# A change to a kernel

A Trainium2 kernel in raw Bass. Each change is traced through the code before it is run; then its result is given, and at the end why.

## The inputs

From the reference program:

~~~python
kernel_name = 'mk_seq_preln_d4_jaxref_r8_6b16f7'
~~~

The reference program's inputs, by name, type and shape:

~~~text
L0_attn_x: float32 [8, 512, 128]
L0_attn_Wq: float32 [128, 128]
L0_attn_Wk: float32 [128, 64]
L0_attn_Wv: float32 [128, 64]
L0_attn_memory: float32 [64, 64]
L0_attn_memory_norm: float32 [64]
L0_attn_memory_weight: float32 [1]
L0_ffn_gate_v: float32 [8, 128]
L0_ffn_gate_g: float32 [8]
L0_ffn_gate_b: float32 [8]
L0_ffn_w1_v: float32 [8, 512, 128]
L0_ffn_w1_g: float32 [8, 512]
L0_ffn_b1: float32 [8, 512]
L0_ffn_w2_v: float32 [8, 128, 512]
L0_ffn_w2_g: float32 [8, 128]
L0_ffn_b2: float32 [8, 128]
L1_attn_qK: float32 [128, 128]
L1_attn_qV: float32 [128, 128]
L1_attn_kK: float32 [128, 128]
L1_attn_kV: float32 [128, 128]
L1_attn_vK: float32 [128, 128]
L1_attn_vV: float32 [128, 128]
L1_attn_pK: float32 [128, 128]
L1_attn_pV: float32 [128, 128]
L1_attn_fK: float32 [512, 128]
L1_attn_fV: float32 [512, 128]
L1_ffn_Wg: float32 [128, 6]
L1_ffn_bg: float32 [6]
L1_ffn_W1: float32 [6, 128, 256]
L1_ffn_b1: float32 [6, 256]
L1_ffn_W2: float32 [6, 256, 128]
L1_ffn_b2: float32 [6, 128]
L2_attn_fw_in_w: float32 [512, 128]
L2_attn_fw_conv_w: float32 [256, 1, 4]
L2_attn_fw_conv_b: float32 [256]
L2_attn_fw_xproj_w: float32 [40, 256]
L2_attn_fw_dt_w: float32 [256, 8]
L2_attn_fw_dt_b: float32 [256]
L2_attn_fw_Alog: float32 [256, 16]
L2_attn_fw_Dp: float32 [256]
L2_attn_fw_out_w: float32 [128, 256]
L2_attn_bw_in_w: float32 [512, 128]
L2_attn_bw_conv_w: float32 [256, 1, 4]
L2_attn_bw_conv_b: float32 [256]
L2_attn_bw_xproj_w: float32 [40, 256]
L2_attn_bw_dt_w: float32 [256, 8]
L2_attn_bw_dt_b: float32 [256]
L2_attn_bw_Alog: float32 [256, 16]
L2_attn_bw_Dp: float32 [256]
L2_attn_bw_out_w: float32 [128, 256]
L2_attn_proj_w: float32 [128, 256]
L2_attn_proj_b: float32 [128]
L2_attn_ln_w: float32 [128]
L2_attn_ln_b: float32 [128]
L2_ffn_gate_W: float32 [128, 8]
L2_ffn_W1: float32 [8, 128, 64]
L2_ffn_b1: float32 [8, 64]
L2_ffn_W2: float32 [8, 64, 128]
L2_ffn_b2: float32 [8, 128]
L2_ffn_Ws1: float32 [128, 64]
L2_ffn_bs1: float32 [64]
L2_ffn_Ws2: float32 [64, 128]
L2_ffn_bs2: float32 [128]
L2_ffn_route_scale: float32 []
L3_attn_Wq: float32 [128, 128]
L3_attn_Wk: float32 [128, 128]
L3_attn_Wv: float32 [128, 128]
L3_ffn_gate_w: float32 [16, 128]
L3_ffn_expert_bias: float32 [16]
L3_ffn_w_gate: float32 [16, 128, 128]
L3_ffn_w_up: float32 [16, 128, 128]
L3_ffn_w_down: float32 [16, 128, 128]
L3_ffn_shared_gate_w: float32 [128, 128]
L3_ffn_shared_up_w: float32 [128, 128]
L3_ffn_shared_down_w: float32 [128, 128]
~~~

## The kernel

This version passes the check below. Parts that the changes do not touch are left out, as marked.

~~~python
from contextlib import ExitStack
import concourse.bass as bass
from concourse import mybir
F32 = mybir.dt.float32
BF16 = mybir.dt.bfloat16
ALU = mybir.AluOpType
ACT = mybir.ActivationFunctionType
AX = mybir.AxisListType
P = 128
NB = 8
L = 512
T = NB * L
NT = T // P
TC = L // P
D = 128
# ... lines 16 to 23 left out
    def __init__(self, eng, sem, base=0):
        self.eng, self.sem, self.value = eng, sem, base
# ... lines 26 to 33 left out
    S.pending, S.clears, S.n_cleared = [], [], len(clears)
# ... lines 35 to 73 left out
def layer_norm(nc, S, src, dst, finish=None):
# ... lines 75 to 77 left out
    S.pending, S.clears, S.primes = [], [], []
# ... lines 79 to 81 left out
    with ExitStack() as ctx:
# ... lines 83 to 90 left out
        mean = ctx.enter_context(nc.psum_tensor(f"ln_mean{call}", [P, 4, L], F32))
        spread = mean
# ... lines 93 to 105 left out
        def _(pe):
# ... lines 107 to 122 left out
            with pe.Fori(0, NB // 2 - 2) as i:
# ... lines 124 to 131 left out
            for c in range(NB):
                pe.wait_ge(S.ln_normed, base + c + 1)
                for t in range(TC):
                    last = nc.tensor.matmul(spread[:, c % 4, t * P:(t + 1) * P], S.sel[:, c * TC + t, :],
# ... lines 136 to 138 left out
        def _(dve):
            for sem, count in primes:
                dve.sem_inc(sem, count)
            with dve.Fori(0, NB) as c:
# ... lines 143 to 147 left out
            nc.vector.tensor_scalar(v[:, :], var[:, :], EPS, None, ALU.add)
# ... lines 149 to 151 left out
            chain(nc.vector.tensor_scalar(v[:, :], v[:, :], -0.5, 1.5, ALU.mult, ALU.add))
# ... lines 153 to 162 left out
            with dve.Fori(0, NB) as c:
                dve.wait_ge(S.ln_spread, base + c + 1)
                nc.vector.tensor_tensor(dst[:, chunk(c)], dst[:, chunk(c)], slot(spread, c, 4),
# ... lines 166 to 170 left out
        def _(act):
            with act.Fori(0, NB // 2) as i:
# ... lines 173 to 185 left out
def gates(nc, S, f, h):
    E, EG, K, kind = f.E, f.EG, f.K, f.kind
    with ExitStack() as ctx:
# ... lines 189 to 207 left out
        def wide(col):
            return col[:, :].rearrange("p (t o) -> p t o", o=1).to_broadcast([P, NT, E])
        def rows(vec):
            return vec.rearrange("p (o e) -> p o e", o=1).to_broadcast([P, NT, E])
# ... lines 212 to 229 left out
        def _(act):
# ... lines 231 to 236 left out
            for c in range(NB):
                act.wait_ge(f.turned_done, c + 1)
                nc.scalar.activation(f.gates_b[:, c * L:(c + 1) * L],
                                     turned[:, c % 2, :, :].rearrange("p t n -> p (t n)"),
                                     ACT.Copy).then_inc(f.turned_copied, 1)
# ... lines 242 to 245 left out
        def _(dve):
# ... lines 247 to 251 left out
            if kind in ("mask", "softmax"):
                step(nc.vector.tensor_tensor(key[:, :, :], logits[:, :, :], rows(f.router_bias), ALU.add))
# ... lines 254 to 256 left out
            else:
                dve.wait_ge(f.score_done, 1)
                step(nc.vector.tensor_tensor(key[:, :, :], score[:, :, :], rows(f.router_bias), ALU.add))
            for e in range(E):
                for lo, hi, op in ((0, e, ALU.is_ge), (e + 1, E, ALU.is_gt)):
                    if hi > lo:
                        last = nc.vector.tensor_tensor(beats[:, :, e, lo:hi], key[:, :, lo:hi],
                                                       key[:, :, e:e + 1].to_broadcast([P, NT, hi - lo]), op)
            step(last)
            step(nc.vector.tensor_reduce(rank[:, :, :], beats[:, :, :, :], AX.X, ALU.add))
            if kind == "mask":
                step(nc.vector.tensor_scalar(gate[:, :, 0:E], rank[:, :, :], float(K), None, ALU.is_lt))
            else:
# ... lines 270 to 278 left out
                step(nc.vector.tensor_reduce(total[:, :], picked[:, :, :], AX.X, ALU.add))
# ... lines 280 to 297 left out
def experts(nc, S, f, h):
    U, R, LAG = len(f.units), 4, 2
# ... lines 300 to 308 left out
    with ExitStack() as ctx:
        hid = ctx.enter_context(nc.psum_tensor(f"{f.name}_hid", [P, 4, L], F32))
        spread = ctx.enter_context(nc.psum_tensor(f"{f.name}_spread", [P, 2, L], F32))
# ... lines 312 to 321 left out
        free = f.multiplied if gated else f.activated
        @block.tensor
        def _(pe):
            with pe.Fori(0, NB) as c:
                for step in range(U + LAG):
# ... lines 327 to 343 left out
                    if step < U and groups[group_of[step]][0] == step:
                        g = group_of[step]
                        pe.wait_ge(f.scaled, U * c + prior_group(g))
                        nc.tensor.matmul(spread[:, g % 2, :], f.units[step].gate, f.gates_b[:, chunk(c)],
# ... lines 348 to 352 left out
        def _(act):
            with act.Fori(0, NB) as c:
# ... lines 355 to 362 left out
        def _(dve):
            def scale(c, u):
# ... lines 365 to 367 left out
                if gated:
                    dve.wait_ge(f.multiplied, U * c + U + u + 1)
# ... lines 370 to 372 left out
                nc.vector.tensor_tensor(s[:, u % R, :], (m if gated else a)[:, u % R, :], spread[:, g % 2, :],
                                        ALU.mult).then_inc(f.scaled, 1)
            with dve.Fori(0, NB) as c:
                for u in range(U):
                    if gated:
                        dve.wait_ge(f.activated, U * c + U + u + 1)
                        nc.vector.tensor_tensor(m[:, u % R, :], a[:, u % R, :], hid[:, 2 * (u % 2) + 1, :],
                                                ALU.mult).then_inc(f.multiplied, 1)
# ... lines 381 to 390 left out
                nc.vector.tensor_tensor(S.x[:, chunk(c)], S.x[:, chunk(c)], y[:, :], ALU.add).then_inc(f.added, 1)
def normalise_weights(nc, S, f):
    E, HT = f.E, 4
    with ExitStack() as ctx:
# ... lines 395 to 431 left out
        def _(dve):
# ... lines 433 to 442 left out
            nc.vector.tensor_tensor(w2, w2, norm2[:, :].rearrange("p (e o d) -> p e o d", e=E, o=1)
                                    .to_broadcast([P, E, HT, D]), ALU.mult).then_inc(f.prep_done, 1)
# ... lines 445 to 463 left out
    s, sem = State(), S.sem
# ... lines 465 to 487 left out
    S.at = s
    S.setup_primes += [(s.maxed, 3), (s.exp_done, 2), (s.pv_done, 2), (s.evacuated, 2)]
def attend(nc, S, a):
# ... lines 491 to 493 left out
    with ExitStack() as ctx:
# ... lines 495 to 526 left out
        def steps(eng, body):
            body(0, True, False, 0)
            body(1, True, True, 1)
            with eng.Fori(1, NB // 2) as i:
# ... lines 531 to 541 left out
        def _(sp):
# ... lines 543 to 589 left out
            with sp.Fori(1, NB // 2 - 1) as i:
# ... lines 591 to 742 left out
        def _(act):
# ... lines 744 to 750 left out
            def evacuate(bb, g):
# ... lines 752 to 754 left out
                nc.scalar.activation(pv_sb[g % 2][:, :], pv[:, :], ACT.Copy).then_inc(s.evacuated, 1)
# ... lines 756 to 805 left out
    s, sem = State(), S.sem
# ... lines 807 to 813 left out
    S.pj = s
    S.setup_primes += [(s.copied, 3), (s.q_parts, 2), (s.k_parts, 2), (s.stored[0], STORES), (s.stored[1], STORES)]
def layer0_project(nc, S, inp, a):
    s, sem = S.pj, S.sem
# ... lines 818 to 822 left out
    with ExitStack() as ctx:
# ... lines 824 to 840 left out
        def _(sp):
# ... lines 842 to 850 left out
            with sp.Fori(0, NB // 2) as i:
# ... lines 852 to 866 left out
        def _(pe):
# ... lines 868 to 890 left out
            with pe.Fori(0, NB // 2 - 1) as i:
# ... lines 892 to 896 left out
        def _(act):
            act.wait_ge(loaded, 16 * 8)
            nc.scalar.activation(S.w_mem[:, :], S.w_mem[:, :], ACT.Sigmoid).then_inc(prepared, 1)
            with act.Fori(0, NB // 2) as i:
                for k in range(2):
# ... lines 902 to 904 left out
                    nc.scalar.activation(qf[k][:, :], q_ps[:, :], ACT.Copy).then_inc(s.copied, 1)
                    act.wait_ge(s.projected, 3 * c + 2)
                    act.wait_ge(s.k_parts, c + 1)
                    nc.scalar.activation(kf[k][:, :], k_ps[0:KV, :], ACT.Copy).then_inc(s.copied, 1)
                    act.wait_ge(s.projected, 3 * c + 3)
                    act.wait_ge(s.stored[k], STORES // 2 * (c - k) + STORES)
                    nc.scalar.activation(vf[k][:, :, :], v_ps[:, :, 0:KV], ACT.Copy).then_inc(s.copied, 1)
# ... lines 912 to 914 left out
        def _(pool):
            with pool.Fori(0, NB // 2) as i:
# ... lines 917 to 928 left out
        def _(dve):
# ... lines 930 to 937 left out
            nc.vector.tensor_scalar(S.w_dot[:, :], S.w_mem[:, :], -1.0, 1.0, ALU.mult, ALU.add)
# ... lines 939 to 947 left out
            def elu(c, base):
                chain = Chain(dve, s.q_step, base)
                dve.wait_ge(expd, c + 1)
                chain(nc.vector.tensor_scalar(sg[:, :], e[:, :], -1.0, 1.0, ALU.mult, ALU.add))
                chain(nc.vector.reciprocal(sg[:, :], sg[:, :]))
                chain(nc.vector.tensor_tensor(sg[:, :], e[:, :], sg[:, :], ALU.mult))
                nc.vector.scalar_tensor_tensor(out=sg[:, :], in0=sg[:, :], scalar=2.0, in1=high[:, :],
                                               op0=ALU.mult, op1=ALU.add).then_inc(sigma, 1)
            def merge(c, base):
# ... lines 957 to 960 left out
                nc.vector.scalar_tensor_tensor(out=S.x[:, chunk(c)], in0=inv[:, :], scalar=S.w_mem[:, 0:1],
                                               in1=S.x[:, chunk(c)], op0=ALU.mult, op1=ALU.add).then_inc(merged, 1)
# ... lines 963 to 969 left out
            with dve.Fori(0, NB // 2 - 1) as i:
# ... lines 971 to 973 left out
def combine(nc, S, a, dst, weight=None):
    sem, nm = S.sem, a.name
    den_loaded, inverse, picked = sem(f"{nm}_den_loaded"), sem(f"{nm}_inverse"), sem(f"{nm}_picked")
    num_loaded = [sem(f"{nm}_num_loaded{k}") for k in range(4)]
    spread, multiplied = sem(f"{nm}_spread"), sem(f"{nm}_multiplied")
    with ExitStack() as ctx:
# ... lines 980 to 986 left out
        def _(sp):
            sp.dma_start(den[:, :], rows[:, DH, :]).then_inc(den_loaded, 16)
            for b in range(NB):
                if b >= 4:
                    sp.wait_ge(multiplied, b - 3)
# ... lines 992 to 1000 left out
        def _(pe):
            pe.wait_ge(picked, 2)
            pe.wait_ge(inverse, 1)
            for b in range(NB):
                if b >= 4:
                    pe.wait_ge(multiplied, b - 3)
                nc.tensor.matmul(inv[:, b % 4, :], pick[:, b, :], den[:, :], start=True, stop=True).then_inc(spread, 1)
        @block.vector
        def _(dve):
            dve.wait_ge(den_loaded, 16)
            nc.vector.reciprocal(den[:, :], den[:, :]).then_inc(inverse, 1)
            for b in range(NB):
                dve.wait_ge(num_loaded[b % 4], 16 * (b // 4 + 1))
                dve.wait_ge(spread, b + 1)
                to = dst[:, b * L:(b + 1) * L]
                if weight is None:
                    nc.vector.tensor_tensor(to, num[:, b % 4, :], inv[:, b % 4, :], ALU.mult).then_inc(multiplied, 1)
                else:
# ... lines 1019 to 1021 left out
                    nc.vector.scalar_tensor_tensor(out=to, in0=num[:, b % 4, :], scalar=weight, in1=to,
                                                   op0=ALU.mult, op1=ALU.add).then_inc(multiplied, 1)
# ... lines 1024 to 1029 left out
    s, sem = State(), S.sem
# ... lines 1031 to 1041 left out
    S.pt = s
    S.setup_primes += [(s.expd, 2), (s.turned, 4), (s.taken, 2), (s.summed, 2), (s.merged, 1)]
def pattention(nc, S, name, src, keys, values, groups, a=None, merge=None):
# ... lines 1045 to 1055 left out
    with ExitStack() as ctx:
# ... lines 1057 to 1075 left out
        if a is not None:
            @block.sync
            def _(sp):
                with sp.Fori(0, NB // 2) as i:
# ... lines 1080 to 1094 left out
        def _(pool):
# ... lines 1096 to 1108 left out
            with pool.Fori(0, NB // 2 - 1) as i:
# ... lines 1110 to 1117 left out
        def _(pe):
            if s.loaded_count:
                pe.wait_ge(s.loaded, s.loaded_count)
            with pe.Fori(0, NB // 2) as i:
# ... lines 1122 to 1160 left out
        def _(act):
            with act.Fori(0, NB // 2) as i:
                for u in range(10):
# ... lines 1164 to 1173 left out
                    if u >= 2:
# ... lines 1175 to 1179 left out
                        nc.scalar.activation(turned[k][:, :, (v % 4) * P:(v % 4 + 1) * P],
                                             tp[:, v % 2, 0:nt * P].rearrange("p (n m) -> p n m", m=P),
                                             ACT.Copy).then_inc(s.taken, 1)
                        if v % 4 == 3 and a is not None:
# ... lines 1184 to 1186 left out
                            nc.scalar.activation(qf[k][:, :], outs[0][:, :], ACT.Copy).then_inc(pj.copied, 1)
                            act.wait_ge(pj.projected, 3 * (pc + c) + 2)
                            act.wait_ge(pj.k_parts, pc + c + 1)
                            nc.scalar.activation(kf[k][:, :], outs[1][:, :], ACT.Copy).then_inc(pj.copied, 1)
                            act.wait_ge(pj.projected, 3 * (pc + c) + 3)
                            act.wait_ge(pj.stored[k], s0 + STORES * i + STORES)
                            nc.scalar.activation(vf[k][:, :], outs[2][:, :], ACT.Copy).then_inc(pj.copied, 1)
        @block.vector
        def _(dve):
# ... lines 1196 to 1210 left out
            with dve.Fori(0, NB // 2) as i:
# ... lines 1212 to 1219 left out
                            merge(dve, 2 * i + k, y)
                    if a is not None and u >= 6:
                        k = u - 6
                        c = 2 * i + k
                        dve.wait_ge(pj.copied, 3 * (pc + c) + 4)
                        dve.wait_ge(pj.stored[k], s0 + STORES * i + STORES)
                        chain = Chain(dve, pj.q_step, pj.q_steps + 3 * c)
                        split3(chain, nc.vector, qf[k][:, :], q_rest[:, :], qp[k]).then_inc(pj.q_parts, 1)
        s.step_base += 16 * NB // 2
def layer1_attention(nc, S, inp):
    a = new_attention(nc, S, "a1", 16, True)
    s = S.pt
    with ExitStack() as ctx:
        def sb(n, shape, dt=F32):
            return ctx.enter_context(nc.sbuf_tensor(f"a1_{n}", shape, dt))
        g = sb("g", [D, T])
        keys, fkeys, pkeys = sb("keys", [D, 3 * P]), sb("fkeys", [D, 4 * P]), sb("pkeys", [D, P])
        values, fvalues, pvalues = sb("values", [P, 3, D]), sb("fvalues", [P, 4, D]), sb("pvalues", [P, D])
        s.loaded = S.sem("a1_loaded")
        loads = [(keys[:, 0:P], inp["a1_qKT"]), (keys[:, P:2 * P], inp["a1_kKT"]), (keys[:, 2 * P:], inp["a1_vKT"]),
                 (values[:, 0, :], inp["L1_attn_qV"]), (values[:, 1, :], inp["L1_attn_kV"]),
                 (values[:, 2, :], inp["L1_attn_vV"]), (pkeys[:, :], inp["a1_pKT"]), (pvalues[:, :], inp["L1_attn_pV"]),
                 (fkeys[:, :], inp["a1_fKT"]), (fvalues[:, :, :], inp["L1_attn_fV"].rearrange("(n p) c -> p n c", p=P))]
        S.pending += [(dst, src, s.loaded) for dst, src in loads]
        s.loaded_count = 16 * len(loads)
        layer_norm(nc, S, S.h, g)
        pattention(nc, S, "a1q", g, keys[:, :], [values[:, n, :] for n in range(3)], [1, 1, 1], a=a)
        attend(nc, S, a)
        combine(nc, S, a, g)
        def merge_inner(dve, c, y):
            nc.vector.tensor_tensor(g[:, chunk(c)], S.h[:, chunk(c)], y[:, :], ALU.add).then_inc(s.merged, 1)
        s.merged_base = 0
        pattention(nc, S, "a1p", g, pkeys[:, :], [pvalues[:, :]], [1], merge=merge_inner)
        layer_norm(nc, S, g, S.h)
        def merge_outer(dve, c, y):
            nc.vector.tensor_tensor(g[:, chunk(c)], g[:, chunk(c)], y[:, :], ALU.add).then_inc(s.merged, 1)
            dve.wait_ge(s.merged, s.merged_base + c + 2)
            nc.vector.tensor_tensor(S.x[:, chunk(c)], S.x[:, chunk(c)], g[:, chunk(c)], ALU.add)
        s.merged_base = NB
        pattention(nc, S, "a1f", S.h, fkeys[:, :], [fvalues[:, n, :] for n in range(4)], [4], merge=merge_outer)
LOG1P = ((1.0091787943684127, 1.1116931889027009), (-0.08503787137606685, 3.273833261641785),
         (-1.43055840539456, 2.7158022586526567), (-2.329466773006516, 0.4346164918572432))
LOG1P_SCALE = 0.0051261021233726485
def layer2_mamba(nc, S, inp):
    sem = S.sem
    INNER, STATES, RANK, TAPS = 2 * D, 16, D // 16, 4
# ... lines 1266 to 1272 stand in the diff
        proj, small = sb("proj", [P, H2, D]), sb("small", [P, 3])
        loaded, prepared, stepped, limited = (sem(f"a2_{n}") for n in ("loaded", "prepared", "stepped", "limited"))
        with ExitStack() as inner:
            def si(n, shape, dt=F32):
                return inner.enter_context(nc.sbuf_tensor(f"a2_{n}", shape, dt))
            cols = {}
            width = 0
            for name, n in (("in", 2 * INNER), ("xproj", H2 * (96 + RANK)), ("out", H2 * D), ("dt_b", H2),
                            ("conv_b", H2), ("Dp", H2), ("Alog", H2 * STATES)):
                cols[name] = (width, width + n)
                width += n
            pack = [si(f"pack{d}", [P, width]) for d in range(2)]
            def w(d, name):
                lo, hi = cols[name]
                return pack[d][:, lo:hi]
            taps = [si(f"taps{d}", [P, TAPS, INNER]) for d in range(2)]
            dt_w = [si(f"dt_w{d}", [96 + RANK, INNER]) for d in range(2)]
            diag = [si(f"diag{d}", [P, H2, P]) for d in range(2)]
            neg_a = [si(f"neg_a{d}", [P, H2 * STATES]) for d in range(2)]
            capped_a = [si(f"capped_a{d}", [P, H2, STATES]) for d in range(2)]
            peak = si("peak", [P, H2, 1])
            u, sz, delta = (si(n, [P, 2, H2, L]) for n in ("u", "sz", "delta"))
            soft_t, soft_r = (si(n, [P, H2, L]) for n in ("soft_t", "soft_r"))
            square = si("square", [P, 2, H2, L])
            shifts = si("shifts", [P, len(LOG1P)])
            xp = si("xp", [96 + RANK, L])
# ... lines 1299 to 1304 stand in the diff
            du = inner.enter_context(nc.psum_tensor("a2_du", [P, H2, L], F32))
            drive = inner.enter_context(nc.psum_tensor("a2_drive", [P, H2, L], F32))
            bc_rows = nc.dram_tensor("a2_bc_rows", (2, 2 * STATES, L), F32).ap()
            with nc.Block() as block:
                @block.sync
                def _(sp):
                    for d, (pk, cv, dw) in enumerate(((inp["a2_fw_packT"], inp["a2_fw_convT"], inp["a2_fw_dtT"]),
                                                      (inp["a2_bw_packT"], inp["a2_bw_convT"], inp["a2_bw_dtT"]))):
                        sp.dma_start(pack[d][:, :], pk).then_inc(loaded, 16)
                        sp.dma_start(taps[d][:, :, :].rearrange("p j c -> p (j c)"), across(cv, TAPS * INNER)
                                     ).then_inc(loaded, 16)
                        sp.dma_start(dt_w[d][96:, :], dw).then_inc(loaded, 16)
                    sp.dma_start(proj[:, :, :].rearrange("p k c -> p (k c)"), inp["a2_projT"]).then_inc(loaded, 16)
                    sp.dma_start(small[:, :], inp["a2_smallT"]).then_inc(loaded, 16)
                @block.vector
                def _(dve):
                    for q, (shift, _) in enumerate(LOG1P):
                        nc.vector.memset(shifts[:, q:q + 1], shift)
                    dve.wait_ge(loaded, 8 * 16)
                    for d in range(2):
                        nc.vector.tensor_scalar(w(d, "Alog"), w(d, "Alog"), 88.0, None, ALU.min).then_inc(limited, 1)
                    for d in range(2):
                        nc.vector.tensor_tensor(
                            taps[d][:, :, :], taps[d][:, :, :],
                            w(d, "in")[:, 0:INNER].rearrange("p (o c) -> p o c", o=1).to_broadcast([P, TAPS, INNER]),
                            ALU.mult)
                        for k in range(H2):
                            nc.vector.tensor_scalar(diag[d][:, k, :], S.ident[:, :], w(d, "Dp")[:, k:k + 1], None,
                                                    ALU.mult)
                        dve.wait_ge(prepared, d + 1)
                        nc.vector.tensor_scalar(neg_a[d][:, :], neg_a[d][:, :], -1.0, None, ALU.mult)
                @block.scalar
                def _(act):
                    act.wait_ge(limited, 2)
                    for d in range(2):
                        nc.scalar.activation(neg_a[d][:, :], w(d, "Alog"), ACT.Exp).then_inc(prepared, 1)
            conv_done, u_done, z_done, sz_done = (sem(f"a2_{n}_done") for n in ("conv", "u", "z", "sz"))
# ... lines 1342 to 1350 stand in the diff
            STEPS_DVE = 5
            def wait(eng, s, value):
                if not isinstance(value, int) or value > 0:
                    eng.wait_ge(s, value)
            def h_of(b, off=0, n=L):
                return S.h[:, bass.ds(b * L + off, n)]
# ... lines 1357 to 1372 stand in the diff
                    last.then_inc(y_done, 1)
            def pe_out(U, d):
                nc.tensor.wait_ge(gated_done, U + 1)
                for k in range(H2):
                    lo = cols["out"][0] + k * D
                    last = nc.tensor.matmul(bank[:, 0, :], pack[d][:, lo:lo + D], gated[:, k, :],
                                            start=(k == 0), stop=(k == H2 - 1))
                last.then_inc(o_summed, 1)
            def pe_project(b, U):
                nc.tensor.wait_ge(o_done, U + 1)
                for d in range(2):
                    last = nc.tensor.matmul(bank[:, 0, :], proj[:, d, :], o[:, d, :], start=(d == 0), stop=(d == 1))
                last.then_inc(p_summed, 1)
            def pe_conv(b, d, k, taps_now=tuple(reversed(range(TAPS)))):
                for j in taps_now:
                    shift = TAPS - 1 - j
                    n = L - shift
                    dst, src = (bank[:, k, shift:L], h_of(b, 0, n)) if d == 0 else (bank[:, k, 0:n], h_of(b, shift, n))
                    last = nc.tensor.matmul(dst, taps[d][:, j, k * P:(k + 1) * P], src,
                                            start=(j == TAPS - 1), stop=(j == 0))
                if taps_now[-1] == 0:
                    last.then_inc(conv_done, 1)
            def pe_z(b, d, V):
                for n, k in enumerate((1, 0)):
                    nc.tensor.wait_ge(u_done, 2 * V + n + 1)
                    nc.tensor.matmul(bank[:, k, :], pack[d][:, INNER + k * P:INNER + (k + 1) * P], h_of(b),
                                     start=True, stop=True).then_inc(z_done, 1)
            def pe_xproj(d, V):
                nc.tensor.wait_ge(sz_done, 2 * V + 1)
                for k in range(H2):
                    lo = cols["xproj"][0] + k * (96 + RANK)
                    last = nc.tensor.matmul(bank[0:96 + RANK, 1, :], pack[d][:, lo:lo + 96 + RANK], u[:, d, k, :],
                                            start=(k == 0), stop=(k == H2 - 1))
                last.then_inc(xproj_done, 1)
            def pe_dpre(d, V):
                nc.tensor.wait_ge(sz_done, 2 * V + 2)
                nc.tensor.wait_ge(xp_copied, V + 1)
                for k in range(H2):
                    nc.tensor.matmul(bank[:, k, :], dt_w[d][96:, k * P:(k + 1) * P], xp[96:, :],
                                     start=True, stop=True).then_inc(dpre_done, 1)
            def pe_unit(b, d, first, last_unit):
                U = 2 * b + d
                nb, nd = (b, 1) if d == 0 else (b + 1, 0)
                for n in range(STATES):
                    if n < TAPS and not last_unit:
                        if n == 0:
                            nc.tensor.wait_ge(soft_read, 2 * U + 2)
# ... lines 1420 to 1422 left out
                    elif not first:
                        pe_gate_sum(U - 1, 1 - d, STATES - LAG + n)
                    if n == 4 and not first:
                        nc.tensor.wait_ge(soft_read, 2 * U + 1)
                        pe_out(U - 1, 1 - d)
                    if n == 5 and not first and d == 0:
                        pe_project(b - 1, U - 1)
                    if last_unit:
                        continue
                    if n == 6:
                        nc.tensor.wait_ge(soft_read, 2 * U + 1)
                        wait(nc.tensor, o_done, U)
                        wait(nc.tensor, p_done, b)
                        pe_conv(nb, nd, 0)
                    if n == 7:
                        pe_z(nb, nd, U + 1)
                    if n == 8:
                        pe_xproj(nd, U + 1)
                    if n == 9:
                        pe_dpre(nd, U + 1)
            def act_silu(d, V):
                for n, k in enumerate((1, 0)):
                    nc.scalar.wait_ge(conv_done, 2 * V + n + 1)
                    nc.scalar.activation(u[:, d, k, :], bank[:, k, :], ACT.Silu, bias=w(d, "conv_b")[:, k:k + 1]
                                         ).then_inc(u_done, 1)
                for n, k in enumerate((1, 0)):
                    nc.scalar.wait_ge(z_done, 2 * V + n + 1)
                    nc.scalar.activation(sz[:, d, k, :], bank[:, k, :], ACT.Silu).then_inc(sz_done, 1)
            def act_copy_xproj(V):
                nc.scalar.wait_ge(xproj_done, V + 1)
                wait(nc.scalar, rows_stored, 16 * V)
                wait(nc.scalar, dpre_done, 2 * V)
                nc.scalar.activation(xp[:, :], bank[0:96 + RANK, 1, :], ACT.Copy).then_inc(xp_copied, 1)
            def act_soft(d, V):
                wait(nc.scalar, delta_done, V)
                for k in range(H2):
                    nc.scalar.wait_ge(dpre_done, 2 * V + k + 1)
                    nc.scalar.activation(soft_t[:, k, :], bank[:, k, :], ACT.Abs, bias=w(d, "dt_b")[:, k:k + 1])
                    nc.scalar.activation(soft_r[:, k, :], bank[:, k, :], ACT.Relu, bias=w(d, "dt_b")[:, k:k + 1]
                                         ).then_inc(soft_read, 1)
                nc.scalar.wait_ge(soft_read, 2 * V + 2)
                nc.scalar.activation(soft_t[:, :, :], soft_t[:, :, :], ACT.Exp, scale=-1.0).then_inc(soft_done, 1)
                nc.scalar.wait_ge(soft_done, V + 1)
            def act_square(V, q):
                wait(nc.scalar, multiplied, len(LOG1P) * V + q - 1)
                nc.scalar.activation(square[:, q % 2, :, :], soft_t[:, :, :], ACT.Square, bias=shifts[:, q:q + 1]
                                     ).then_inc(squared, 1)
            def act_decay(U, d, n):
                wait(nc.scalar, scanned, H2 * (STATES * U + n - 3))
                for k in range(H2):
# ... lines 1473 to 1478 stand in the diff
                nc.scalar.wait_ge(delta_done, U + 1)
# ... lines 1480 to 1487 stand in the diff
                                             ).then_inc(p_done, 1)
                    if last_unit:
                        continue
                    if n == 7:
                        act_silu(nd, U + 1)
                    if n == 8:
                        act_copy_xproj(U + 1)
                    if n == 9:
                        act_soft(nd, U + 1)
                    if 10 <= n < 10 + len(LOG1P):
                        act_square(U + 1, n - 10)
            def dve_factor(d, V, q):
                nc.vector.wait_ge(squared, len(LOG1P) * V + q + 1)
                if q == 0:
                    nc.vector.wait_ge(soft_done, V + 1)
                else:
                    nc.vector.wait_ge(multiplied, len(LOG1P) * V + q)
                nc.vector.scalar_tensor_tensor(delta[:, d, :, :], square[:, q % 2, :, :], LOG1P[q][1],
                                               soft_t[:, :, :] if q == 0 else delta[:, d, :, :], ALU.add, ALU.mult
                                               ).then_inc(multiplied, 1)
            def dve_delta(d, V):
                chain = Chain(nc.vector, dve_step, STEPS_DVE * V)
                nc.vector.wait_ge(multiplied, len(LOG1P) * (V + 1))
                chain(nc.vector.scalar_tensor_tensor(delta[:, d, :, :], delta[:, d, :, :], LOG1P_SCALE, soft_r[:, :, :],
                                                     ALU.mult, ALU.add))
                chain(nc.vector.tensor_reduce(peak[:, :, 0], delta[:, d, :, :], AX.X, ALU.max))
                chain(nc.vector.tensor_scalar(peak[:, :, :], peak[:, :, :], 1.0, None, ALU.max))
                chain(nc.vector.reciprocal(peak[:, :, :], peak[:, :, :]))
                chain(nc.vector.tensor_scalar(peak[:, :, :], peak[:, :, :], -2.0 ** 125, None, ALU.mult))
                nc.vector.tensor_tensor(capped_a[d][:, :, :], neg_a[d][:, :].rearrange("p (k n) -> p k n", k=H2),
                                        peak[:, :, :].to_broadcast([P, H2, STATES]), ALU.max).then_inc(delta_done, 1)
# ... lines 1519 to 1524 stand in the diff
                if n == 0:
# ... lines 1526 to 1531 stand in the diff
                                            ).then_inc(drive_done, 1)
            def dve_scan(U, d, n, between=lambda: None):
                s = STATES * U + n
                nc.vector.wait_ge(decay_done, s + 1)
                wait(nc.vector, g_used, s - 7)
                way = slice(None) if d == 0 else slice(None, None, -1)
                for k in range(H2):
                    nc.vector.wait_ge(drive_done, H2 * s + k + 1)
                    nc.vector.tensor_tensor_scan(g[:, n % 8, k, way], decay[:, n % 4, k, way],
                                                 drive[:, k, way], 0.0, ALU.mult, ALU.add).then_inc(scanned, 1)
                    if k == 0:
                        between()
            def dve_gated(U, d):
                nc.vector.wait_ge(y_done, U + 1)
                wait(nc.vector, o_summed, U)
                nc.vector.tensor_tensor(gated[:, :, :], y[:, :, :], sz[:, d, :, :], ALU.mult).then_inc(gated_done, 1)
            def dve_o(b, d, U):
                nc.vector.wait_ge(o_summed, U + 1)
                wait(nc.vector, p_summed, b)
                nc.vector.tensor_tensor(o[:, d, :], bank[:, 0, :], h_of(b), ALU.add).then_inc(o_done, 1)
            def dve_unit(b, d, first, last_unit):
                U = 2 * b + d
                nd = 1 - d
                for n in range(STATES):
                    dve_drive(U, n)
                    if n == STATES - 1 and not last_unit:
                        dve_scan(U, d, n, lambda: dve_du(nd, U + 1))
                    else:
                        dve_scan(U, d, n)
                    if n == 2 and not first:
                        dve_gated(U - 1, nd)
                    if n == 4 and not first:
                        dve_o(b if d == 1 else b - 1, nd, U - 1)
                    if last_unit:
                        continue
                    if 10 <= n < 10 + len(LOG1P):
# ... lines 1568 to 1575 stand in the diff
                        nc.gpsimd.wait_ge(spread_loaded[pair % 4], 16 * (2 * U + pair // 4 + 1))
                    nc.gpsimd.wait_ge(scanned, H2 * (s + 1))
# ... lines 1578 to 1587 stand in the diff
                wait(nc.sync, g_done, STATES * (U - 1))
                nc.sync.dma_start(bc_rows[d], xp[0:2 * STATES, :]).then_inc(rows_stored, 16)
                nc.sync.wait_ge(rows_stored, 16 * (U + 1))
                for pair in range(STATES // 2):
                    wait(nc.sync, g_done, STATES * U + 2 * pair - 6)
                    nc.sync.dma_start(spread[:, pair % 4, :, :].rearrange("p r n -> p (r n)"),
                                      bc_rows[d, 4 * pair:4 * pair + 4, :].rearrange("(o r) n -> o (r n)", o=1)
                                      .to_broadcast([P, 4 * L])).then_inc(spread_loaded[pair % 4], 16)
            block = inner.enter_context(nc.Block())
            @block.sync
            def _(sp):
                for b in range(NB):
                    sp_unit(b, 0)
                    sp_unit(b, 1)
            @block.tensor
            def _(pe):
                pe_conv(0, 0, 1)
                pe_conv(0, 0, 0)
                pe_z(0, 0, 0)
                pe_xproj(0, 0)
                pe_dpre(0, 0)
                pe_unit(0, 0, True, False)
                pe_unit(0, 1, False, False)
                with pe.Fori(0, NB - 2) as i:
                    pe_unit(i + 1, 0, False, False)
                    pe_unit(i + 1, 1, False, False)
                pe_unit(NB - 1, 0, False, False)
                pe_unit(NB - 1, 1, False, True)
                for n in range(STATES - LAG, STATES):
                    pe_gate_sum(UNITS - 1, 1, n)
                pe_out(UNITS - 1, 1)
                pe_project(NB - 1, UNITS - 1)
            @block.scalar
            def _(act):
                act_silu(0, 0)
                act_copy_xproj(0)
                act_soft(0, 0)
                for q in range(len(LOG1P)):
                    act_square(0, q)
                act_unit(0, 0, True, False)
                act_unit(0, 1, False, False)
                with act.Fori(0, NB - 2) as i:
                    act_unit(i + 1, 0, False, False)
                    act_unit(i + 1, 1, False, False)
                act_unit(NB - 1, 0, False, False)
                act_unit(NB - 1, 1, False, True)
                act.wait_ge(p_summed, NB)
                nc.scalar.activation(out_of(NB - 1), bank[:, 0, :], ACT.Identity, bias=small[:, 0:1]).then_inc(p_done, 1)
            @block.vector
            def _(dve):
                for q in range(len(LOG1P)):
                    dve_factor(0, 0, q)
                dve_delta(0, 0)
                dve_du(0, 0)
                dve_unit(0, 0, True, False)
                dve_unit(0, 1, False, False)
                with dve.Fori(0, NB - 2) as i:
                    dve_unit(i + 1, 0, False, False)
                    dve_unit(i + 1, 1, False, False)
                dve_unit(NB - 1, 0, False, False)
                dve_unit(NB - 1, 1, False, True)
                dve_gated(UNITS - 1, 1)
                dve_o(NB - 1, 1, UNITS - 1)
            @block.gpsimd
            def _(pool):
                pool_unit(0, 0)
                pool_unit(0, 1)
                with pool.Fori(0, NB - 1) as i:
                    pool_unit(i + 1, 0)
                    pool_unit(i + 1, 1)
        def finish(dve, c):
            nc.vector.scalar_tensor_tensor(S.x[:, chunk(c)], S.h[:, chunk(c)], small[:, 1:2], S.x[:, chunk(c)],
                                           ALU.mult, ALU.add).then_inc(stepped, 1)
            dve.wait_ge(stepped, c + 1)
            nc.vector.tensor_scalar(S.x[:, chunk(c)], S.x[:, chunk(c)], small[:, 2:3], None, ALU.add)
        layer_norm(nc, S, S.h, S.h, finish)
def layer3_attention(nc, S, inp):
    sem = S.sem
    scale = float(D) ** -0.5
    with ExitStack() as ctx:
        def sb(n, shape, dt=F32):
            return ctx.enter_context(nc.sbuf_tensor(f"a3_{n}", shape, dt))
        wq, wk, wv = sb("wq", [D, D]), sb("wk", [D, D]), sb("wv", [D, D])
        q, km, v = sb("q", [P, NB, L]), sb("km", [P, NB, L]), sb("v", [P, NB, L])
        attn = sb("attn", [P, NB, TC, L])
        loaded, h_copied, projected, copied = sem("a3_loaded"), sem("a3_h"), sem("a3_projected"), sem("a3_copied")
        cleared = sem("a3_cleared")
        with ExitStack() as inner:
            hc = [inner.enter_context(nc.sbuf_tensor(f"a3_hc{k}", [P, L], F32)) for k in range(2)]
            bank = inner.enter_context(nc.psum_tensor("a3_bank", [P, 6, L], F32))
            block = inner.enter_context(nc.Block())
            @block.sync
            def _(sp):
                for w, name in ((wq, inp["a3_WqT"]), (wk, inp["a3_WkT"]), (wv, inp["a3_WvT"])):
                    sp.dma_start(w[:, :], name).then_inc(loaded, 16)
            @block.gpsimd
            def _(pool):
                with pool.Fori(0, NB // 2) as i:
                    for k in range(2):
                        c = 2 * i + k
                        pool.wait_ge(projected, 3 * c + 3)
                        alone(pool, S)
                        nc.gpsimd.tensor_copy(hc[k][:, :], S.h[:, chunk(c)]).then_inc(h_copied, 1)
                nc.gpsimd.memset(attn[:, :, :, :], 1e-9).then_inc(cleared, 1)
            @block.tensor
            def _(pe):
                pe.sem_inc(projected, 6)
                pe.wait_ge(loaded, 48)
                with pe.Fori(0, NB // 2) as i:
                    for k in range(2):
                        c = 2 * i + k
                        pe.wait_ge(copied, 3 * c + 1)
                        nc.tensor.matmul(bank[:, 3 * k, :], wq[:, :], S.h[:, chunk(c)], start=True, stop=True
                                         ).then_inc(projected, 1)
                        pe.wait_ge(h_copied, c + 1)
                        pe.wait_ge(copied, 3 * c + 2)
                        for j in range(TC):
                            last = nc.tensor.matmul(bank[:, 3 * k + 1, j * P:(j + 1) * P], hc[k][:, j::TC], wk[:, :],
                                                    start=True, stop=True)
                        last.then_inc(projected, 1)
# ... lines 1708 to 1713 left out
            def _(act):
                act.sem_inc(copied, 6)
                with act.Fori(0, NB // 2) as i:
                    for k in range(2):
                        c = 2 * i + k
                        for n, dst in enumerate((q, km, v)):
                            act.wait_ge(projected, 3 * c + 6 + n + 1)
                            nc.scalar.activation(dst[:, bass.ds(c, 1), :].rearrange("p o n -> p (o n)"),
                                                 bank[:, 3 * k + n, :], ACT.Copy).then_inc(copied, 1)
# ... lines 1723 to 1726 left out
        with ExitStack() as inner:
# ... lines 1728 to 1732 left out
            def over_batches(col, w):
                return col[:, 0:w].rearrange("p (o w) -> p o w", o=1).to_broadcast([P, NB, w])
# ... lines 1735 to 1749 left out
            def _(dve):
# ... lines 1751 to 1760 left out
                def divide(n):
# ... lines 1762 to 1765 left out
                    chain(nc.vector.tensor_reduce(total[:, 0:w], e[:, n % 2, :, 0:w].rearrange("p b w -> p w b"),
                                                  AX.X, ALU.add))
# ... lines 1768 to 1776 left out
            def _(pool):
                for j in range(TC):
                    pool.wait_ge(divided, [u[0] for u in units].index(j) + 1)
# ... lines 1780 to 1783 left out
        with ExitStack() as inner:
# ... lines 1785 to 1797 left out
            def _(dve):
                for b in range(NB):
                    dve.wait_ge(summed, b + 1)
                    nc.vector.tensor_tensor(S.x[:, b * L:(b + 1) * L], S.x[:, b * L:(b + 1) * L], y[:, b % 4, :],
                                            ALU.add).then_inc(added, 1)
# ... lines 1803 to 1808 left out
def new_mixture(S, name, kind, E, EG, K, func, units, factor=1.0, prep_steps=0):
    sem = S.sem
# ... lines 1811 to 1824 left out
    f.multiplied = sem(f"{name}_multiplied") if func == ACT.Silu and kind == "sigmoid_bias" else None
# ... lines 1826 to 1831 left out
    f.primes = [(s, units) for s in (f.activated, f.multiplied, f.scaled, f.used) if s is not None] + [(f.added, 1)]
    f.n_loads = 0
    return f
def across(src, n, lo=0):
    return src[lo:lo + n].rearrange("(o n) -> o n", o=1).to_broadcast([P, n])
# ... lines 1837 to 1839 left out
def load_b2(S, f, b2, src, E, shared=None):
# ... lines 1841 to 1884 left out
def mixture_2(S, inp, sb):
# ... lines 1886 to 1901 left out
    spread = [S.sel_pair[:, u, :] for u in range(E // 2)] + [S.sel[:, E, :]]
    f.units = [Unit(w1[:, u * P:(u + 1) * P], w2[:, u * D:(u + 1) * D], spread[u], u, bias=b1[:, u:u + 1])
# ... lines 1904 to 1927 left out
def build(nc, inp, out, stages):
    S = State()
    with ExitStack() as ctx:
        def sb(name, shape, dt=F32):
            return ctx.enter_context(nc.sbuf_tensor(name, shape, dt))
        def sem(name):
            handle = nc.alloc_semaphore(name=name)
            handles.append(handle)
            return handle
        handles = []
        S.sem = sem
        S.pending, S.clears, S.primes, S.setup_primes = [], [], [], []
        S.ln_calls = 0
        S.x = sb("x", [D, T])
        S.h = sb("h", [D, T])
        S.ones, S.mean_w, S.eps = sb("ones", [P, P]), sb("mean_w", [P, P]), sb("eps", [P, 1])
        S.ident, S.ident_b = sb("ident", [P, P]), sb("ident_b", [P, P], BF16)
        S.sel, S.sel_pair = sb("sel", [96, SELW, P], BF16), sb("sel_pair", [96, 4, P], BF16)
        S.x_loaded, S.setup_step, S.cleared = sem("x_loaded"), sem("setup_step"), sem("cleared")
        S.stored, S.passed = sem("stored"), sem("passed")
        S.ln_mean, S.ln_centered, S.ln_squared, S.ln_var = (sem(f"ln_{n}") for n in ("mean", "centered", "squared", "var"))
        S.ln_std, S.ln_rstd, S.ln_rows, S.ln_spread = (sem(f"ln_{n}") for n in ("std", "rstd", "rows", "spread"))
        S.ln_normed, S.ln_step, S.ln_turned = sem("ln_normed"), sem("ln_step"), sem("ln_turned")
# ... lines 1951 to 1958 left out
        S.w_mem, S.w_dot = sb("w_mem", [P, 1]), sb("w_dot", [P, 1])
# ... lines 1960 to 1988 left out
        last = ExitStack()
# ... lines 1990 to 2070 left out
~~~

## The check

Each version is built for the chip and then run in the instruction-level simulator with its race detector on. The run must end, and the outputs must be finite and agree with the reference within bounds. A version can fail by a data race, a semaphore race, a deadlock, NaN or inf, wrong values, a read of memory that it has not written, or a refusal by the build. The simulator fills memory that was never written with NaN and refuses most reads of bytes that still belong to an earlier tile. The race detector takes semaphore waits and drains, with what follows from them, as order. Queue order serves between TensorE's matmuls and transposes, except in the row-tile case below; on another engine it does not order a compute instruction's write after an earlier compute instruction's read, whatever the distance. It also counts as data races, when nothing orders them, two engines on one PSUM bank and 32-partition quadrant, reads included; two matmuls from different row tiles of one tiling mode into one bank and quadrant; and two Pool instructions in which different Q7 cores both read or both write the same 16 partitions, the cores being counted from each operand's start partition. A wait on an engine's compute instruction covers its earlier compute instructions. Most reads of SBUF or PSUM bytes last written under another tensor's name are refused, padding included.

## Change 1, to the kernel above

~~~diff
--- before.py
+++ after.py
@@ -1266,7 +1266,7 @@
     H2 = INNER // P
     UNITS = 2 * NB
     LAG = 3
-    PAIRED = (1, 4, 6, 11)
+    BY_POOL = (2, 4, 11, 13, 15)
     with ExitStack() as ctx:
         def sb(n, shape, dt=F32):
             return ctx.enter_context(nc.sbuf_tensor(f"a2_{n}", shape, dt))
@@ -1299,6 +1299,7 @@
             spread = si("spread", [P, 4, 4, L])
             decay = si("decay", [P, 4, H2, L])
             g = si("g", [P, 8, H2, L])
+            du_s, pd = si("du_s", [P, H2, L]), si("pd", [P, 2, H2, L])
             gated, o = si("gated", [P, H2, L]), si("o", [P, 2, L])
             bank = inner.enter_context(nc.psum_tensor("a2_bank", [P, 2, L], F32))
             y = inner.enter_context(nc.psum_tensor("a2_y", [P, H2, L], F32))
@@ -1342,9 +1343,10 @@
             xproj_done, xp_copied, rows_stored = sem("a2_xproj_done"), sem("a2_xp_copied"), sem("a2_rows_stored")
             spread_loaded = [sem(f"a2_spread_loaded{r}") for r in range(4)]
             dpre_done, soft_read, soft_done = sem("a2_dpre_done"), sem("a2_soft_read"), sem("a2_soft_done")
-            squared, multiplied, paired = sem("a2_squared"), sem("a2_multiplied"), sem("a2_paired")
+            squared, multiplied = sem("a2_squared"), sem("a2_multiplied")
             delta_done, du_done, dve_step = sem("a2_delta_done"), sem("a2_du_done"), sem("a2_dve_step")
             decay_done = sem("a2_decay_done")
+            du_copied, pd_done = sem("a2_du_copied"), sem("a2_pd_done")
             drive_done, scanned, g_done, g_used = (sem(f"a2_{n}") for n in ("drive_done", "scanned", "g_done", "g_used"))
             y_done, gated_done, o_summed, o_done, p_summed, p_done = (
                 sem(f"a2_{n}") for n in ("y_done", "gated_done", "o_summed", "o_done", "p_summed", "p_done"))
@@ -1357,16 +1359,12 @@
             def out_of(b):
                 return h_of(b)
             def pe_gate_sum(U, d, n):
-                if n in PAIRED:
-                    return
-                if n - 1 in PAIRED:
-                    nc.tensor.wait_ge(paired, len(PAIRED) * U + PAIRED.index(n - 1) + 1)
                 nc.tensor.wait_ge(g_done, STATES * U + n + 1)
                 if n == 0:
                     wait(nc.tensor, gated_done, U)
                 for k in range(H2):
                     last = nc.tensor.matmul(y[:, k, :], S.ident[:, :], g[:, n % 8, k, :], start=(n == 0), stop=False)
-                last.then_inc(g_used, 2 if n - 1 in PAIRED else 1)
+                last.then_inc(g_used, 1)
                 if n == STATES - 1:
                     for k in range(H2):
                         last = nc.tensor.matmul(y[:, k, :], diag[d][:, k, :], u[:, d, k, :], start=False, stop=True)
@@ -1473,6 +1471,17 @@
                     last = nc.scalar.activation(decay[:, n % 4, k, :], delta[:, d, k, :], ACT.Exp,
                                                 scale=capped_a[d][:, k, n:n + 1])
                 last.then_inc(decay_done, 1)
+            def act_du(U):
+                nc.scalar.wait_ge(du_done, U + 1)
+                wait(nc.scalar, pd_done, len(BY_POOL) * U)
+                nc.scalar.activation(du_s[:, :, :], du[:, :, :], ACT.Copy).then_inc(du_copied, 1)
+            def act_drive(U, d, m):
+                i, s = BY_POOL.index(m), STATES * U + m
+                nc.scalar.wait_ge(pd_done, len(BY_POOL) * U + i + 1)
+                for k in range(H2):
+                    nc.scalar.wait_ge(scanned, H2 * (s - 1) + k + 1)
+                    nc.scalar.activation(drive[:, k, :], pd[:, (len(BY_POOL) * d + i) % 2, k, :], ACT.Copy
+                                         ).then_inc(drive_done, 1)
             def act_unit(b, d, first, last_unit):
                 U = 2 * b + d
                 nd = 1 - d
@@ -1480,8 +1489,13 @@
                 for n in range(STATES):
                     if n == 0:
                         act_decay(U, d, 0)
+                        act_du(U)
                     if n < STATES - 1:
                         act_decay(U, d, n + 1)
+                    if n - 1 in BY_POOL:
+                        act_drive(U, d, n - 1)
+                    if n == STATES - 1 and n in BY_POOL:
+                        act_drive(U, d, n)
                     if n == 6 and not first and d == 0:
                         nc.scalar.wait_ge(p_summed, b)
                         nc.scalar.activation(out_of(b - 1), bank[:, 0, :], ACT.Identity, bias=small[:, 0:1]
@@ -1519,6 +1533,7 @@
             def dve_du(d, V):
                 nc.vector.wait_ge(delta_done, V + 1)
                 wait(nc.vector, drive_done, H2 * STATES * V)
+                wait(nc.vector, du_copied, V)
                 nc.vector.tensor_tensor(du[:, :, :], delta[:, d, :, :], u[:, d, :, :], ALU.mult).then_inc(du_done, 1)
             def dve_drive(U, n):
                 s, pair = STATES * U + n, n // 2
@@ -1526,6 +1541,8 @@
                     nc.vector.wait_ge(du_done, U + 1)
                 if n % 2 == 0:
                     nc.vector.wait_ge(spread_loaded[pair % 4], 16 * (2 * U + pair // 4 + 1))
+                if n in BY_POOL:
+                    return
                 for k in range(H2):
                     wait(nc.vector, scanned, H2 * (s - 1) + k + 1)
                     nc.vector.tensor_tensor(drive[:, k, :], du[:, k, :], spread[:, pair % 4, n % 2, :], ALU.mult
@@ -1568,8 +1585,23 @@
                         dve_factor(nd, U + 1, n - 10)
                     if n == 10 + len(LOG1P):
                         dve_delta(nd, U + 1)
+            def pool_drive(U, d, m):
+                i, pair = BY_POOL.index(m), m // 2
+                if i == 0:
+                    nc.gpsimd.wait_ge(du_copied, U + 1)
+                nc.gpsimd.wait_ge(spread_loaded[pair % 4], 16 * (2 * U + pair // 4 + 1))
+                if i >= 2:
+                    nc.gpsimd.wait_ge(drive_done, H2 * (STATES * U + BY_POOL[i - 2] + 1))
+                else:
+                    wait(nc.gpsimd, drive_done, H2 * (STATES * (U - 1) + BY_POOL[i - 2] + 1))
+                nc.gpsimd.tensor_tensor(pd[:, (len(BY_POOL) * d + i) % 2, :, :], du_s[:, :, :],
+                                        spread[:, pair % 4, m % 2:m % 2 + 1, :].to_broadcast([P, H2, L]),
+                                        ALU.mult).then_inc(pd_done, 1)
             def pool_unit(b, d):
                 U = 2 * b + d
+                for m in BY_POOL:
+                    if m < 4:
+                        pool_drive(U, d, m)
                 for n in range(STATES):
                     s, pair = STATES * U + n, n // 2
                     if n % 2 == 0:
@@ -1578,10 +1610,8 @@
                     nc.gpsimd.tensor_tensor(g[:, n % 8, :, :], g[:, n % 8, :, :],
                                             spread[:, pair % 4, 2 + n % 2:3 + n % 2, :].to_broadcast([P, H2, L]),
                                             ALU.mult).then_inc(g_done, 1)
-                    if n - 1 in PAIRED:
-                        nc.gpsimd.wait_ge(g_done, s + 1)
-                        nc.gpsimd.tensor_tensor(g[:, n % 8, :, :], g[:, n % 8, :, :], g[:, (n - 1) % 8, :, :], ALU.add
-                                                ).then_inc(paired, 1)
+                    if n + 4 in BY_POOL:
+                        pool_drive(U, d, n + 4)
             def sp_unit(b, d):
                 U = 2 * b + d
                 nc.sync.wait_ge(xp_copied, U + 1)
~~~

### Trace

1. The hunks in order.
 - `PAIRED` becomes `BY_POOL = (2, 4, 11, 13, 15)`.
 - New SBUF `du_s` [P,2,L] and `pd` [P,2,2,L].
 - Semaphore `paired` goes; `du_copied` and `pd_done` come.
 - `pe_gate_sum` sums every n and increments `g_used` by 1.
 - New `act_du` (ACT reads PSUM `du`, writes `du_s`) and `act_drive` (ACT reads `pd`, writes PSUM `drive`), both placed in `act_unit`.
 - `dve_du` also waits for `du_copied`; `dve_drive` returns for n in `BY_POOL`.
 - New `pool_drive`, called in `pool_unit`; the Pool pair add goes.

2. Legality. Pool reads `du_s` and `spread` and writes `pd`, all SBUF. ACT reads and writes fp32 PSUM. H2 is 2, and `du`, `drive`, `bank` and `y` take two banks each, 8 in total. `to_broadcast([P, H2, L])` from `[P,1,L]` matches the form already used for `g`. The first `du_s` read follows `du_copied`, and the first `pd` read follows `pd_done`, so every new byte has a writer.

3. Space grows by 4096 + 8192 = 12288 bytes per partition. The visible mamba tensors, in bytes:
 - pack 2·4056, taps 8192, dt_w and diag 4096, neg_a and capped_a 512;
 - u, sz and delta 24576, soft 8192, square 8192, xp 2048;
 - spread 32768, decay 16384, g 32768, gated and o 8192.
 These make 154032. With the new pair 166320, and with `proj` 167344. `x` and `h` add 32768, giving 200112; the ones, mean, ident, ident_b and sel_pair tensors add 2816, giving 202928. `sel` has at least 32 columns of 256 bytes, giving 211120, plus some tens of bytes of small columns. The limit is about 208 KiB, about 212,800. SELW and lines 1951 to 1958 are left out, so the total is close but cannot be closed. The printed part fits.

4. Removing the pairing. Does any `g_used` count break? Each n now adds 1, so 16 per unit, and `wait(nc.vector, g_used, s - 7)` for slot n % 8 needs s-8 summed, which is count s-7. That matches. `g_done` still counts one per n, and the PE waits for `STATES * U + n + 1`. The removed `paired` wait protected only a sum that no longer exists.

5. `pd` slots. For d=0 the slots for i=0..4 are 0,1,0,1,0; for d=1 they are 1,0,1,0,1. Unit U=1, i=0 uses slot 1, last held by U=0, i=3 (m=13), and `BY_POOL[-2]` is 13. Its i=1 uses slot 0, last held by m=15, and `BY_POOL[-1]` is 15. Within a unit, i=2 waits for the drive of m=2. At U=0 the negative target skips the wait, with both slots fresh. The counts are `drive_done` 2·(s+1), reached only after both ACT copies of that state. The slots are protected.

6. `drive` banks. For U=0, m=2, ACT copies k=0 after `scanned` ≥ 3, which is scan (1,0), the last reader of bank 0. DVE may then be on scan (1,1), which reads bank 1, another bank. ACT copies k=1 after `scanned` ≥ 4. DVE scan (2,0) waits for `drive_done` ≥ 5 and scan (2,1) for 6. DVE writes n=3 after its own scans of n=2. No two engines meet in a `drive` bank.
 The increments of `drive_done` come from two engines. DVE's n=1 increments precede scan (1,0), which precedes ACT's first; ACT's two precede DVE's n=3. Each threshold has one set of increments.

7. Deadlock at the late states. ACT at iteration 12 issues decay 13 (`scanned` ≥ 20), then drive 11 (`scanned` of state 10), then square 2, which waits for `multiplied` of factor 0, issued by DVE at n=10. At iteration 13, square 3 waits for factor 1 at DVE n=11, already fed. Iteration 14 supplies drive 13 after decay 15, which needs state 11 scanned. Iteration 15 supplies drive 15 after state 14. `dve_du` for the next unit sits between the scans of n=15 and needs `drive_done` 32; ACT's k=1 copy needs only scans of n=14. Pool's drive 15 comes after g 11, and its slot wait is for drive 11, which DVE needed to scan n=12 soon after; ACT's drive 11 waits on Pool's drive 11, issued after g 7. There is no cycle.

8. `spread` reads by Pool. Drive m=11 runs at n=7, and pair 5's load needs `g_done` ≥ 4, already issued. SP overwrites pair 5's slot only after Pool's g 11, queued behind drive 11, so waits on `g_done` cover the read. For m=2 the pool waits for pair 1, and DVE keeps its even-n wait before returning. These close.

9. `du_s` and `du` writes. ACT rewrites `du_s` after `pd_done` ≥ 5U, covering all Pool readers of the previous unit. DVE rewrites `du` for unit V after `du_copied` ≥ V, so after ACT read unit V-1. The write sides close.

10. `du` reads. Can ACT and DVE be in a `du` bank together? ACT's copy is `nc.scalar.activation(du_s[:, :, :], du[:, :, :], ACT.Copy)` behind `nc.scalar.wait_ge(du_done, U + 1)`. DVE's read is `nc.vector.tensor_tensor(drive[:, k, :], du[:, k, :], ...)` for n=0, behind the same `du_done`, `spread_loaded[0]` and, for U>0, `scanned`. For U=0, n=0, DVE needs `du_done` ≥ 1 and `spread_loaded[0]` ≥ 16. ACT needs `du_done` ≥ 1 only, as `pd_done` 0 is skipped.
 Could DVE's read be after ACT's? Here that needs DVE to wait, directly or through another engine's signal, on `du_copied` or on an ACT event after `act_du`. Decay 0 is issued before `act_du`, so scan 0's `decay_done` ≥ 1 does not cover it. Decay 1 is issued after it, but DVE waits for `decay_done` ≥ 2 only in scan 1, after drives 0 and 1. The `spread_loaded` chain comes from `xp_copied`, which ACT issued before `act_du`.
 Could ACT's read be after DVE's? ACT waits on no `drive_done`, and decay 0 and 1 wait for `scanned` at n-3 and n-2, older states. So nothing orders them.

11. The Trainium skill's PSUM page says that ScalarE-read with VectorE-read on one bank and quadrant collides too, raising an error and returning wrong data. The check counts it likewise. Both operands span all 128 partitions, ACT's spans both `du` banks and each DVE read lies in one of them, so drives 0 and 1 of unit 0 already conflict with `act_du(0)`, and each later unit repeats it.

12. Weighing. Slots, semaphore counts and progress close; space is tight and partly unseen. The unordered ACT and DVE reads of `du` exist on every run of unit 0, whatever the schedule, so the forecast is a race report over a PSUM bank.

Verdict before the run: it fails with a data race (chance of passing: 5 in 100).

### Result

The version failed with a data race.

~~~text
PsumBankConflict: PSUM bank conflict (core 0): DVE READ(a2_du) and the earlier Activation READ(a2_du) both use PSUM bank 4, partitions 0-31, and nothing orders them: the earlier instruction is Activation instruction #1360 and engine DVE is only synchronized with Activation instructions through #1357.
Prior Instruction I-16109 : ACT Activation wait:S[a2_du_done]>=1 out=[dt.float32@a2_du_s_set:[[1024, 128], [1, 1024]]] in=[dt.float32@a2_du_set:[[1024, 128], [1, 1024]], 0, 1, 0] func=ActivationFunctionType.Copy  update:S[a2_du_copied]++1
Current Instruction I-17001 : DVE TensorTensor wait:S[a2_spread_loaded0]>=16 out=[dt.float32@a2_drive_set:[[1024, 128], [1, 512]]] in=[dt.float32@a2_du_set:[[1024, 128], [1, 512]], dt.float32@a2_spread_set:[[8192, 128], [1, 512]]] op=AluOpType.mult  update:S[a2_drive_done]++1
~~~

## Trying a fix

Step 10 found this: in bank 4 Activation #1360 is `act_du(0)`, and the DVE product is `dve_drive(0, 0)`, synchronized only through #1357. A DVE wait for `du_copied` at n=0 orders every `du` read of the unit behind ACT's copy.

~~~diff
--- before.py
+++ after.py
@@ -1540,4 +1540,5 @@
                 if n == 0:
                     nc.vector.wait_ge(du_done, U + 1)
+                    nc.vector.wait_ge(du_copied, U + 1)
                 if n % 2 == 0:
                     nc.vector.wait_ge(spread_loaded[pair % 4], 16 * (2 * U + pair // 4 + 1))
~~~

Count U+1 of `du_copied` comes from `act_du(U)`, so both `du` banks are free of ACT before drive 0. `act_du(U)` needs only `du_done`, decay 0 on older scans and Pool's products of the previous unit, all issued before this wait, so no cycle appears. The next copy follows the next `dve_du`, so the count is safe. No space is added. The risk left is a hidden fault in left-out lines or in the mixed `drive_done` increments. Chance of passing: 86 in 100.

The patched version passed the check.

The run confirms that one DVE wait for `du_copied` at n = 0 is enough for the check; the patched version was not run on a chip. The patch cures the fault. It gives up the overlap of drives 0 and 1, and of the scan of n = 0 between them, with ACT's copy. The forecast's "needs only" is too narrow: `act_unit` also waits on `delta_done`, which `dve_delta` raises before `dve_du`, so no cycle follows.

## Why change 1 failed

The deciding rule is in the check's text: two engines on one PSUM bank and quadrant conflict when nothing orders them, reads included. Before the change, the printed lines let only DVE write and read `du`, so no second engine could meet it there.

A chip could be harmed if the reads overlap. The Trainium skill's PSUM page measures ScalarE and VectorE reads of one bank and quadrant raising `PSUM_COLLISION` and mostly returning wrong data. This kernel was not run there.

The trace in hindsight. The forecast before the first run was right, and step 10 decided it.

Step 5 has one false detail: "At U=0 the negative target skips the wait". For i = 0 the target is 2·(-16 + 13 + 1) = -4, but for i = 1 it is 2·(-16 + 15 + 1) = 0. `wait` skips both, so the finding stands.

Step 7 names the wrong scan in "which DVE needed to scan n=12 soon after". The scan of n = 11 already waits for drive 11, and Pool's g 11, ahead of drive 15, waits for that scan. The slot wait is therefore already met, and the finding of no cycle stands.

Step 3 rested on left-out lines and could not close the space total; the run reached the simulator, which settles it for the build. The patched version keeps `act_du`, `act_drive` and the `pd` slots and passes, which supports steps 5 to 7 and 9 under the checker.

To carry over. When a change gives a second engine an access, even a read, to a PSUM bank that another engine uses, check that their accesses to the same bank and 32-partition quadrant are ordered. For two reads, a shared wait on the writer does not order them.
